# A change to a kernel

A Trainium2 kernel in raw Bass. Each change is traced through the code before it is run; then its result is given, and at the end why.

## The kernel

This version passes the check below. Parts that the changes do not touch are left out, as marked.

~~~python
from contextlib import ExitStack
import concourse.bass as bass
from concourse import mybir
P = 128
F32 = mybir.dt.float32
BF16 = mybir.dt.bfloat16
F16 = mybir.dt.float16
I32 = mybir.dt.int32
ALU = mybir.AluOpType
ACT = mybir.ActivationFunctionType
X = mybir.AxisListType.X
BIG = 1.0e30
# ... lines 13 to 16 left out
def graph_layers(nc, x, xT, src, dst, etype, w0, w1, W, WT, attn_src, attn_dst, out):
    N, D = x.shape
    E = src.shape[0]
# ... lines 20 to 30 left out
    BLK = -(-STEPS // P)
# ... lines 32 to 39 left out
    BK = NT // 2
    SPAN = 2 * P
    KR = BLK * P
    FULLR = E // KR
    PP = 4
    TB = PP * BLK
    NBT = -(-(-(-E // KR)) // PP)
    HC = P // 2
    WW = (TB * P + BK * (2 * HC - 2)) // HC
# ... lines 49 to 53 left out
    MASKED = 18
    EARLY = BK - MASKED
    WIDE_AT, WAB_AT = 20, 28
    assert WW <= P and COLS <= KR and OH <= 512 and E <= P * KR and NP_ * 512 < 2 ** 24
# ... lines 58 to 70 left out
    with ExitStack() as ctx:
# ... lines 72 to 77 left out
        region = sb("region", [P, RW], F32)
# ... lines 79 to 92 left out
        bucket_row = sb("bucket_row", [1, KR], I32)
        wab = sb("wab", [P, DC, 2 * RH], F32)
        job_row = sb("job_row", [1, 32], I32)
        ps = ctx.enter_context(nc.psum_tensor("ps", [P, 8, 512], F32))
        def view(base, at, *shape):
            n = 1
            for s in shape:
                n *= s
            v = base[:, at:at + n]
            names = "abcd"[:len(shape)]
            if len(shape) > 1:
                v = v.rearrange(f"p ({' '.join(names)}) -> p {' '.join(names)}",
                                **{k: s for k, s in zip(names, shape)})
            return v
        GA = 13312
        src_i = view(region, 0, KR).bitcast(I32)
        dst_i = view(region, KR, KR).bitcast(I32)
        loc_i = view(region, 2 * KR, KR).bitcast(I32)
        bt = view(region, 3 * KR, KR)
        v_row = view(region, 4 * KR, KR)
        q_row = view(region, 5 * KR, KR)
        inside = view(region, 6 * KR, KR)
        far = [view(region, (9 + n) * KR, KR) for n in range(2)]
        o = 11 * KR
        earlier, batch_first, batch_past = [view(region, o + P * n, P) for n in range(3)]; o += 3 * P
        wide = view(region, o, 8 * PP, 2 * BK); o += 16 * PP * BK
        jumps = view(region, o, 8 * PP, BK)
        before = view(region, o, BK, BK)
        col_upto = view(region, o + BK * BK, BLK, BK); o += 8 * PP * BK
        assert BK * BK + BLK * BK <= 8 * PP * BK
        cnt, cols_f, key, col_at, col_128, new_f, wins_to, base, start, rank, col_end = \
            [view(region, o + BK * n, BK) for n in range(11)]; o += 11 * BK
        cols_i = view(region, o, BK).bitcast(I32); o += BK
        ends_i = view(region, o, 2, BK).bitcast(I32); o += 2 * BK
        ends_f = view(region, o, 2, BK); o += 2 * BK
        wd = view(region, o, 2, BK); o += 2 * BK
        col_of = view(region, o, BLK, BK); o += BLK * BK
        assert o <= GA and P // PP == 8 * PP
        it_i = view(region, 8 * KR, KR).bitcast(I32)
        def view16(base, at, *shape):
            n = 1
            for d in shape:
                n *= d
            assert n % 2 == 0
            flat = base[:, at:at + n // 2].bitcast(F16)
            names = "abcd"[:len(shape)]
            return flat.rearrange(f"p ({' '.join(names)}) -> p {' '.join(names)}", **{k: d for k, d in zip(names, shape)})
        S_c = [view16(region, COLS // 2 * n, COLS) for n in range(2)]
        halves = [view16(region, 2 * KR + 2 * HC * n, 2, 2, HC) for n in range(2)]
        part_i = view(region, 2 * KR, KR).bitcast(I32)
        v_high, v_low = [view16(region, KR + KR // 2 * n, KR) for n in range(2)]
        same = [view16(region, 3 * KR + HC * TB // 2 * n, TB // 2, HC, 2) for n in range(2)]
        w_h, p_h = [view16(region, 5 * KR + KR // 2 * n, KR) for n in range(2)]
        grid_p = view16(region, 6 * KR, HC, 2)
        grid_w = view16(region, 7 * KR, WW, 2)
        assert HC * TB <= 2 * KR and TB % 2 == 0 and HC <= KR and WW <= KR and COLS <= KR and 4 * HC <= KR
        q_i = view(region, 9 * KR, KR).bitcast(I32)
        w_f = view(region, 10 * KR, KR)
        masks = [view(region, GA + KR // 2 * t, KR // 2).bitcast(BF16) for t in range(BK)]
# ... lines 152 to 158 stand in the diff
        y_idx = view(edge_z, o, COLS).bitcast(I32); o += COLS
        y_local = view(edge_z, o, COLS); o += COLS
        w01 = view(edge_z, o, DC, 2 * D); o += 2 * DC * D
        x_t = [view(edge_z, o + 2 * DC * P * n, DC, 2 * P) for n in range(2)]; o += 4 * DC * P
        y_two = [view(edge_z, o + 2 * D * n, 2, D) for n in range(2)]; o += 4 * D
        misc = view(nodes, NT * D, NT * H)
        w_i = view(edge_z, o, KR).bitcast(I32); o += KR
        p_i = view(edge_z, o, KR).bitcast(I32); o += KR
        v_col = view(edge_z, o, KR).bitcast(I32); o += KR
        assert o <= ZW
        w_nat = view(nodes, NT * D - R * DC * D, R, DC, D)
        sums0 = view(nodes, 0, NT * D)
        o = 0
        step_f = view(region, o, BLK, 4 * P)
        rows_i = view(region, o, 3, BLK, P).bitcast(I32); o += 3 * BLK * P
        firsts = view(region, o, KP); o += KP
        at_f = o
        rows_f = view(region, o, BLK, 4 * P); o += BLK * 4 * P
        cmp = view(region, o, KP); o += KP
        o = at_f
        dm = view(region, o, BLK, P + 1); o += BLK * (P + 1)
        valid = view(region, o, BLK, P); o += BLK * P
        kl_rows = view(region, o, BLK, KW); o += BLK * KW
        near_bf = view(region, o, BLK * P // 2).bitcast(BF16).rearrange("p (b e) -> p b e", b=BLK); o += BLK * P // 2
        near = view(region, o, BLK, P); o += BLK * P
        step_local = view(region, o, BLK, P); o += BLK * P
        square = view(region, o, 2).bitcast(I32); o += 2
        links_c = view(region, 0, 2, B)
        links_x = view(region, 2 * B, 2, H, SLOTS)
        prep_end = o
        assert at_f + BLK * 5 * P <= prep_end - BLK * P
        kf = misc[:, 16:24]
        jfi = misc[:, 32:40].bitcast(I32)
        cf = misc[:, 40:48]
        i_f = misc[:, 48:56]
        j_f = misc[:, 56:64]
        j128 = misc[:, 64:72]
        i_i = misc[:, 72:80].bitcast(I32)
        j_i = misc[:, 80:88].bitcast(I32)
        b_f = misc[:, 88:96]
        acol = misc[:, 96:96 + 2 * DC].rearrange("p (a c) -> p a c", a=2)
        hsel = misc[:, 104:108]
        tmp4 = misc[:, 112:116]
        four_i = misc[:, 128:256].bitcast(I32)
        pt_i = misc[:, 256:257].bitcast(I32)
        blk = misc[:, 264:264 + DC * 2 * H].rearrange("p (c n) -> p c n", c=DC)
        goes_f = misc[:, 192:192 + 8 * PP]
        goes_i = misc[:, 224:224 + 8 * PP].bitcast(I32)
        col_i = misc[:, 296:296 + 8 * PP].bitcast(I32)
        odd_i = misc[:, 328:328 + 8 * PP].bitcast(I32)
        goes_col = misc[:, 360:360 + 8 * PP]
        sides = misc[:, 128:128 + 16 * PP].rearrange("p (s k) -> p s k", s=2)
        o = prep_end
        wT_sb = view(region, o, DC, R * D); o += DC * R * D
        x_two = [view(region, o + 2 * D * h, 2, D) for h in range(2)]; o += 4 * D
        h_out = view(region, o, R, AW); o += R * AW
        h_rows = [h_out] + [view(region, o + R * AW * n, R, AW) for n in range(2)]
        assert 2 * R * AW <= 4 * D * RING
# ... lines 217 to 261 left out
                  [view(edge_z, 4864 + 2 * D * h, 2, D) for h in range(6)]; o += 4 * D
        assert 12 * D <= NT * RH
        assert o <= 4864
        o = 0
        den = view(region, o, NT, H); o += NT * H
        rden = view(region, o, NT, H); o += NT * H
        res = [view(region, o + 2 * D * h, 2, D) for h in range(8)]; o += 16 * D
        fin = [view(region, o + D * h, D) for h in range(8)]; o += 8 * D
        minus_mean = [view(region, o + 2 * h, 2) for h in range(4)]; o += 8
        shift = [view(region, o + 2 * h, 2) for h in range(4)]; o += 8
        moments_at = [view(region, o + 4 * h, 2, 2) for h in range(4)]; o += 16
        veps_at = [view(region, o + 2 * h, 2) for h in range(4)]; o += 8
        rstd_at = [view(region, o + 2 * h, 2) for h in range(4)]; o += 8
        names = """pads_set edges_in acol_in w_in iotas setup sort_ps sort_in y_ps y_done y_kept bt_made masked counted v_made
            wd_made cells_made scans summed wp_made split_made grids_made at_made at_filled win_v win_a moved halves_made s_near s_made
            o_ps y_ready segs0 sel0_near sel0_made added0 pool_turns rows_stored firsts_made step_rows steps_stored
            tables_ps tables_out local_out lasts_io near_kept firsts_io kl_kept links_io links_made wT_in relu_made
            stats_made stats_seen aggr_made veps_made rstd_made xn_made xt_ps xts_made unit_made unit_copied h_stored jobs_made
            begun mask_made st_near st_made b_made prod_made bsel_made z_made zl_made turned sloped run_made
            hm_made lev_ps lev_in swept picked_made fore_made drop_made carry_kept peaked shifted factors fm_made fm_ps
            scaled exps w_turned w_ready aparts sel_made acc_zero msgs segs added den_made rden_made res_made sum_made
            x2_ps fin_made""".split()
        (pads_set, edges_in, acol_in, w_in, iotas, setup, sort_ps, sort_in, y_ps, y_done, y_kept, bt_made, masked,
         counted, v_made, wd_made, cells_made, scans, summed, wp_made, split_made, grids_made, at_made, at_filled, win_v, win_a, moved,
         halves_made, s_near, s_made, o_ps, y_ready, segs0, sel0_near, sel0_made, added0, pool_turns, rows_stored,
         firsts_made, step_rows, steps_stored, tables_ps, tables_out, local_out, lasts_io, near_kept, firsts_io,
         kl_kept, links_io, links_made, wT_in, relu_made, stats_made, stats_seen, aggr_made, veps_made, rstd_made,
         xn_made, xt_ps, xts_made, unit_made, unit_copied, h_stored, jobs_made, begun, mask_made, st_near, st_made,
         b_made, prod_made, bsel_made, z_made, zl_made, turned, sloped, run_made, hm_made, lev_ps, lev_in, swept,
         picked_made, fore_made, drop_made, carry_kept, peaked, shifted, factors, fm_made, fm_ps, scaled, exps,
         w_turned, w_ready, aparts, sel_made, acc_zero, msgs, segs, added, den_made, rden_made, res_made, sum_made,
         x2_ps, fin_made) = [sem(n) for n in names]
        xt_in = [sem(f"xt_in{h}") for h in range(2)]
        y_stored = [sem(f"y_stored{h}") for h in range(2)]
        x1_kept = [sem(f"x1_kept{h}") for h in range(2)]
        near_in = [sem(f"near_in{h}") for h in range(2)]
        kl_in = [sem(f"kl_in{h}") for h in range(2)]
        links_in = [sem(f"links_in{h}") for h in range(2)]
        x1_in = [sem(f"x1_in{h}") for h in range(8)]
        stored = [sem(f"stored{h}") for h in range(4)]
        gath0 = [sem(f"gath_first{s}") for s in range(RING)]
        gath = [[sem(f"gath{s}{q}") for q in range(4)] for s in range(4)]
        block = ctx.enter_context(nc.Block())
        ds = bass.ds
        ITN = NT // 2
        assert NT % 2 == 0
        SU = {}
        PS = {"counts": 1, "v": 2, "wide": 2, "wab": 7, "q": 8, "bucket": 9}
        IN = {"v": 2, "wide": 6, "wab": 7, "q": 9, "w_f": 10, "bucket": 12, "cells": 12}
        def in_pairs(eng, first, end, body):
            with eng.Fori(0, (end - first) // 2) as i:
                for n in range(first, first + 2):
                    body(2 * i + n, n % 2, i + n // 2)
            if (end - first) % 2:
                body(end - 1, (end - 1) % 2, (end - 1) // 2)
        def is_batch(b):
            return not isinstance(b, int) or 0 <= b < NB
        def in_batches(body):
# ... lines 320 to 331 stand in the diff
        NU = 10 * (BK - 1) + 6
        def done_at(t):
            return -(-(min(t + 1, BK - 1) * USED // (BK - 1)) // 4) - 1
        def turn_at(t):
            return done_at(t) + (9 if t < BK - 1 else 13)
        LATE = 25
        assert all(done_at(t) < NG for t in range(BK)) and done_at(BK - 2) == NG - 1
        def unit_at(t, k):
            return done_at(t) + (10 if t < BK - 1 else 19) + 9 * k // 10
        def units_of(t):
            return [(h, q) for h in range(2) for q in range(5) if t < BK - 1 or h == 0 or q == 4]
        @block.vector
        def _(v):
            n = [0]
            def do(ins):
                n[0] += 1
                ins.then_inc(setup, 1)
                v.wait_ge(setup, n[0])
            v.memset(src_i, NT * P).then_inc(pads_set, 1)
            v.memset(dst_i, 0).then_inc(pads_set, 1)
            v.memset(minus_half[:, :], -0.5).then_inc(pads_set, 1)
            v.wait_ge(iotas, 2)
            do(v.tensor_copy(iota_c, it_i[:, 0:COLS]))
            do(v.tensor_copy(iota_row[:, :], it_i[:, 0:P]))
            do(v.tensor_copy(iota_n[:, :], it_i[:, 0:SPAN]))
            do(v.tensor_copy(part[:, :], pt_i))
            do(v.tensor_copy(iota8[:, :], it_i[:, 0:R]))
            do(v.tensor_scalar(four_i, it_i[:, 0:P], PP // 2, PP // 2, ALU.logical_shift_right, ALU.logical_shift_left))
            SU["iotas"] = n[0]
            do(v.tensor_scalar(ident[:, :], iota_row[:, :], part[:, 0:1], None, ALU.is_equal))
            do(v.memset(ones[:, :], 1.0))
            do(v.tensor_scalar(earlier, iota_row[:, :], part[:, 0:1], None, ALU.is_gt))
            do(v.tensor_copy(batch_first, four_i))
            do(v.tensor_scalar(batch_past, batch_first, float(PP), part[:, 0:1], ALU.add, ALU.is_gt))
            do(v.tensor_scalar(batch_first, batch_first, part[:, 0:1], None, ALU.is_gt))
            for b in range(BLK):
                last = v.tensor_scalar(kf[:, b:b + 1], part[:, 0:1], float(P * b), None, ALU.add)
            do(last)
            v.wait_ge(edges_in, 16 * 6)
            do(v.tensor_scalar(loc_i, src_i, 8, None, ALU.logical_shift_right))
            v.tensor_copy(bt, loc_i).then_inc(bt_made, 1)
            v.wait_ge(bt_made, 1)
            for t in range(MASKED):
                v.tensor_scalar(masks[t], bt, float(t), 0.0, ALU.is_equal, ALU.add,
                                accum_out=cnt[:, t:t + 1]).then_inc(masked, 1)
            do(v.tensor_scalar(loc_i, src_i, SPAN - 1, None, ALU.bitwise_and))
            do(v.scalar_tensor_tensor(out=v_row, in0=dst_i, scalar=512.0, in1=loc_i, op0=ALU.mult, op1=ALU.add))
            do(v.tensor_scalar(inside, bt, float(BK), None, ALU.is_lt))
            v.scalar_tensor_tensor(out=v_row, in0=v_row, scalar=1.0, in1=inside, op0=ALU.add,
                                   op1=ALU.mult).then_inc(v_made, 1)
            v.wait_ge(v_made, 1)
            v.wait_ge(acol_in, 32)
            do(v.memset(blk, 0.0))
            for h in range(H // DC):
                do(v.tensor_scalar(hsel[:, h:h + 1], part[:, 0:1], float(HD * h), None, ALU.is_ge))
                do(v.tensor_scalar(tmp4[:, h:h + 1], part[:, 0:1], float(HD * (h + 1)), None, ALU.is_lt))
            do(v.tensor_tensor(hsel[:, 0:4], hsel[:, 0:4], tmp4[:, 0:4], ALU.mult))
            for c in range(DC):
# ... lines 390 to 423 left out
            v.wait_ge(masked, MASKED)
            v.wait_ge(counted, BK - MASKED)
# ... lines 426 to 431 left out
            for t in range(BK):
                if t == 1:
                    v.wait_ge(sort_in, IN["v"])
                if t >= 2:
                    v.wait_ge(summed, t)
                v.tensor_tensor_scan(ranks[t % 2], ones[:, 0:1].to_broadcast([P, KR]), masks[t], start[:, t:t + 1],
                                     ALU.mult, ALU.add).then_inc(scans, 1)
                if t >= 1:
                    put(t - 1)
            put(BK - 1)
            v.wait_ge(sort_in, IN["wide"])
            do(v.scalar_tensor_tensor(out=jumps, in0=wide[:, :, 0:BK], scalar=part[:, 0:1], in1=wide[:, :, BK:2 * BK],
                                      op0=ALU.is_le, op1=ALU.mult))
            do(v.tensor_reduce(goes_f, jumps, X, ALU.add))
            do(v.tensor_scalar(goes_i, goes_f, part[:, 0:1], None, ALU.add))
            do(v.tensor_scalar(col_i, goes_i, 1, None, ALU.logical_shift_right))
            do(v.tensor_scalar(odd_i, goes_i, 1, None, ALU.bitwise_and))
            do(v.tensor_copy(goes_col, col_i))
            SU["goes"] = n[0]
            do(v.tensor_copy(sides[:, 1, :], odd_i))
            do(v.tensor_scalar(sides[:, 0, :], sides[:, 1, :], -1.0, 1.0, ALU.mult, ALU.add))
            v.tensor_scalar(part_i, v_col, 11, 4, ALU.logical_shift_right, ALU.logical_shift_left).then_inc(split_made, 1)
            v.tensor_scalar(v_col, v_col, 2047, None, ALU.bitwise_and).then_inc(split_made, 1)
            v.wait_ge(split_made, 2)
            v.tensor_copy(v_high, part_i).then_inc(split_made, 1)
            v.tensor_scalar(v_low, v_col, 2.0 ** -7, None, ALU.mult).then_inc(split_made, 1)
            v.wait_ge(sort_in, IN["q"])
            v.tensor_scalar(w_i, q_i, 6, None, ALU.logical_shift_right).then_inc(wp_made, 1)
            v.tensor_scalar(p_i, q_i, HC - 1, None, ALU.bitwise_and).then_inc(wp_made, 1)
            v.wait_ge(wp_made, 2)
            v.tensor_copy(p_h, p_i).then_inc(wp_made, 1)
            v.tensor_copy(w_h, w_i).then_inc(wp_made, 1)
            v.wait_ge(grids_made, 2)
            v.wait_ge(split_made, 4)
            v.wait_ge(wp_made, 4)
            def rows_of(row, k, n):
                return row[:, TB * k:TB * k + TB].rearrange("p (t b) -> p t b", b=2).unsqueeze(2).to_broadcast([P, TB // 2, n, 2])
            def grid(row, n):
                return row.unsqueeze(1).to_broadcast([P, TB // 2, n, 2])
            def places_of(k):
                v.tensor_tensor(same[k % 2], grid(grid_p, HC), rows_of(p_h, k, HC), ALU.is_equal).then_inc(at_made, 1)
            def values_of(k):
                v.wait_ge(at_made, k + 1)
                if k >= 3:
                    v.wait_ge(moved, k - 2)
                v.tensor_tensor(at[k % 3][:, 0, :, :, :], same[k % 2], rows_of(v_high, k, HC), ALU.mult).then_inc(at_filled, 1)
                v.tensor_tensor(at[k % 3][:, 1, :, :, :], same[k % 2], rows_of(v_low, k, HC), ALU.mult).then_inc(at_filled, 1)
            def windows_of(k):
                if k >= 4:
                    v.wait_ge(moved, k - 3)
                v.tensor_tensor(win[k % 4], grid(grid_w, WW), rows_of(w_h, k, WW), ALU.is_equal).then_inc(win_v, 1)
            def halves_of(k):
                v.wait_ge(moved, k + 1)
                if k >= 2:
                    v.wait_ge(o_ps, k - 1)
                v.tensor_tensor(halves[k % 2][0:WW, :, :, :],
                                ps[0:WW, 2 + k % 2, 0:2 * HC].rearrange("p (v n) -> p v n", v=2).unsqueeze(2)
                                .to_broadcast([WW, 2, 2, HC]),
# ... lines 490 to 495 stand in the diff
                    places_of(k + 1)
                if k + 1 < NBT and not on_scalar(k + 1):
                    windows_of(k + 1)
                if k:
                    halves_of(k - 1)
                if k == 1:
                    do(v.tensor_tensor(col_of, col_at.unsqueeze(1).to_broadcast([P, BLK, BK]),
                                       kf[:, 0:BLK].unsqueeze(2).to_broadcast([P, BLK, BK]), ALU.is_le))
                    do(v.tensor_tensor(col_upto, col_end.unsqueeze(1).to_broadcast([P, BLK, BK]),
                                       kf[:, 0:BLK].unsqueeze(2).to_broadcast([P, BLK, BK]), ALU.is_gt))
                    do(v.tensor_tensor(col_of, col_of, col_upto, ALU.mult))
                    do(v.tensor_tensor(col_of, col_of, iota_row[:, 0:BK].unsqueeze(1).to_broadcast([P, BLK, BK]), ALU.mult))
                    do(v.tensor_reduce(b_f[:, 0:BLK], col_of, X, ALU.add))
                    SU["bucket"] = n[0]
                if k == 3:
                    do(v.tensor_tensor(before[0:1, :, :], rank[0:1, :].unsqueeze(1).to_broadcast([1, BK, BK]),
                                       iota_row[0:1, 0:BK].unsqueeze(2).to_broadcast([1, BK, BK]), ALU.is_equal))
                    do(v.tensor_tensor(before[0:1, :, :], before[0:1, :, :],
                                       iota_row[0:1, 0:BK].unsqueeze(1).to_broadcast([1, BK, BK]), ALU.mult))
                    do(v.tensor_reduce(key[0:1, :], before[0:1, :, :], X, ALU.add))
                    v.tensor_copy(job_row[0:1, 0:BK], key[0:1, :]).then_inc(jobs_made, 1)
            halves_of(NBT - 1)
            for h in range(2):
                v.wait_ge(sort_in, IN["cells"] + h + 1)
                v.tensor_scalar(y_idx[:, h * OH:(h + 1) * OH], cells_i[:, h * OH:(h + 1) * OH], 9, None,
                                ALU.logical_shift_right).then_inc(y_ready, 1)
            v.wait_ge(y_ready, 2)
            do(v.tensor_scalar(cells_i, cells_i, 511, None, ALU.bitwise_and))
            v.tensor_scalar(y_local, cells_i, -1.0, None, ALU.add).then_inc(y_ready, 1)
            def pad_rows():
                for a, pad in enumerate((int(NO_NODE), 0, 0)):
                    v.memset(rows_i[:, a, FULL, :], pad).then_inc(pads_set, 1)
            def edge_rows():
                v.wait_ge(edges_in, 16 * 15)
                for a in range(3):
                    last = v.tensor_copy(rows_f[:, :, a * P:(a + 1) * P], rows_i[:, a, :, :])
                do(last)
                do(v.scalar_tensor_tensor(out=rows_f[:, :, 3 * P:4 * P], in0=rows_f[:, :, P:2 * P], scalar=float(R),
                                          in1=rows_f[:, :, 2 * P:3 * P], op0=ALU.mult, op1=ALU.add))
                SU["rows"] = n[0]
                do(v.tensor_scalar(jfi[:, 0:BLK], rows_i[:, 0, :, 0], 7, None, ALU.logical_shift_right))
                do(v.tensor_copy(cf[:, 0:BLK], jfi[:, 0:BLK]))
                for b in range(BLK):
                    last = v.tensor_scalar(cf[:, b:b + 1], cf[:, b:b + 1], part[:, 0:1], float(P * b), ALU.add, ALU.add)
                do(last)
                SU["firsts"] = n[0]
            def step_tiles():
                v.wait_ge(firsts_made, 1)
                do(v.tensor_copy(firsts, ps[:, 6:8, :].rearrange("p a n -> p (a n)")[:, 0:KP]))
            def step_tiles_of(b):
                do(v.tensor_scalar(cmp[:, 1:ET], firsts[:, 1:ET], kf[:, b:b + 1], None, ALU.is_le))
                do(v.tensor_reduce(i_f[:, b:b + 1], cmp[:, 1:ET], X, ALU.add))
                if b == BLK - 1:
                    do(v.tensor_tensor(j_f[:, 0:BLK], kf[:, 0:BLK], i_f[:, 0:BLK], ALU.subtract))
                    do(v.tensor_scalar(j128[:, 0:BLK], j_f[:, 0:BLK], float(P), None, ALU.mult))
                    do(v.tensor_copy(i_i[:, 0:BLK], i_f[:, 0:BLK]))
                    do(v.tensor_copy(j_i[:, 0:BLK], j_f[:, 0:BLK]))
                    SU["tiles"] = n[0]
# ... lines 554 to 900 left out
        def _(sp):
# ... lines 902 to 938 left out
            sp.dma_start(wT_sb, WT.rearrange("(c p) n -> p c n", p=P)).then_inc(wT_in, 16)
# ... lines 940 to 1133 left out
        def _(a):
            def by_blocks(row):
                return row.rearrange("p (t b) -> p b t", b=BLK)
            def keep_products(tile):
                par, h = tile // 2 % 2, tile % 2
                a.wait_ge(y_ps, tile + 1)
                if tile >= 4 and h == 0:
                    a.wait_ge(y_stored[par], 16 * ((tile // 2 - 2) // 2 + 1))
                a.copy(y_two[par][:, h, :], ps[:, tile % 2, 0:D]).then_inc(y_kept, 1)
                a.copy(sums0[:, tile * D:(tile + 1) * D], ps[:, tile % 2, D:2 * D]).then_inc(y_done, 1)
            keep_products(0)
            a.wait_ge(setup, SU["iotas"])
            a.wait_ge(bt_made, 1)
            for t in range(MASKED, BK):
                k = t - MASKED
                if k >= 2:
                    a.wait_ge(counted, k - 1)
                a.activation(far[k % 2], bt, ACT.Abs, bias=iota_row[:, t:t + 1], scale=-1.0).then_inc(s_near, 1)
                a.wait_ge(s_near, k + 1)
                a.activation(masks[t], far[k % 2], ACT.Relu, bias=ones[:, 0:1], scale=-1.0,
                             accum_out=cnt[:, t:t + 1]).then_inc(counted, 1)
                if k + 1 < EARLY:
                    keep_products(k + 1)
            a.wait_ge(sort_ps, PS["v"])
            for n, blocks in enumerate((slice(0, 4), slice(4, BLK))):
                a.copy(by_blocks(v_col)[:, blocks, :],
                       ps[:, 4 + n, 0:(blocks.stop - blocks.start) * P].rearrange("p (b t) -> p b t", t=P)).then_inc(sort_in, 1)
            for tile in range(EARLY, NT):
                keep_products(tile)
                if tile == WIDE_AT:
                    for n in range(4):
                        a.wait_ge(sort_ps, PS["wide"] + n + 1)
                        a.copy(wide[:, 8 * n:8 * n + 8, :],
                               ps[:, 6 + n % 2, 0:16 * BK].rearrange("p (k n) -> p k n", k=8)).then_inc(sort_in, 1)
                if tile == WAB_AT:
                    a.wait_ge(sort_ps, PS["wab"])
                    wps = ps[:, 6, 0:DC * 2 * RH].rearrange("p (c r a h) -> p c r a h", c=DC, r=R, a=2)
                    for c in range(DC):
                        a.copy(wab[:, c, 0:RH].rearrange("p (r h) -> p r h", r=R), wps[:, c, :, 0, :])
                        last = a.copy(wab[:, c, RH:2 * RH].rearrange("p (h r) -> p r h", r=R), wps[:, c, :, 1, :])
                    last.then_inc(sort_in, 1)
            a.copy(grid_p, iota_row[:, 0:HC].unsqueeze(2).to_broadcast([P, HC, 2])).then_inc(grids_made, 1)
            a.copy(grid_w, iota_row[:, 0:WW].unsqueeze(2).to_broadcast([P, WW, 2])).then_inc(grids_made, 1)
            a.wait_ge(sort_ps, PS["q"])
            for n, blocks in enumerate((slice(0, 4), slice(4, BLK))):
                a.copy(by_blocks(q_i)[:, blocks, :],
                       ps[:, 6 + n, 0:(blocks.stop - blocks.start) * P].rearrange("p (b t) -> p b t", t=P)).then_inc(sort_in, 1)
            a.wait_ge(wp_made, 2)
            a.copy(w_f, w_i).then_inc(sort_in, 1)
            a.wait_ge(sort_in, IN["w_f"])
            def windows_of(k):
                if k >= 4:
                    a.wait_ge(moved, k - 3)
                to = win[k % 4]
                for j in range(TB):
                    last = a.activation(to[:, j, :], iota_row[:, 0:WW], ACT.Abs, bias=w_f[:, TB * k + j:TB * k + j + 1],
                                        scale=-1.0)
                last.then_inc(s_near, 1)
                a.wait_ge(s_near, BK - MASKED + k // 4 + 1 + max(k - 2, 0))
                a.activation(to, to, ACT.Relu, bias=ones[:, 0:1], scale=-1.0).then_inc(win_a, 1)
            def columns_of(k):
# ... lines 1195 to 1207 stand in the diff
                    a.copy(bucket_row[0:1, 0:512], ps[0:1, 0, :]).then_inc(sort_in, 1)
                    a.copy(bucket_row[0:1, 512:KR], ps[0:1, 1, 0:KR - 512]).then_inc(sort_in, 1)
            a.wait_ge(o_ps, NBT)
            for h in range(2):
                a.activation(cells_i[:, h * OH:(h + 1) * OH], ps[:, 4 + h, 0:OH], ACT.Copy, scale=128.0).then_inc(sort_in, 1)
            a.wait_ge(y_ready, 3)
            def column_one_hots(c):
                if c >= SEL:
                    a.wait_ge(segs0, 4 * (c - SEL) + 4)
                for u in range(4):
                    last = a.activation(sel0[c % SEL][:, u, :], iota_n[:, :], ACT.Abs,
                                        bias=y_local[:, 4 * c + u:4 * c + u + 1], scale=-1.0)
                last.then_inc(sel0_near, 1)
                a.wait_ge(sel0_near, c + 1)
                a.activation(sel0[c % SEL].rearrange("p u n -> p (u n)"), sel0[c % SEL].rearrange("p u n -> p (u n)"), ACT.Relu,
                             bias=ones[:, 0:1], scale=-1.0).then_inc(sel0_made, 1)
            def turned_tables(b):
                a.wait_ge(tables_ps, b + 1)
                cols = slice(b * P, b * P + P)
                a.copy(type_t[:, cols], ps[:, 6, 0:P])
                a.copy(idx_t[:, cols], ps[:, 6, P:2 * P]).then_inc(tables_out, 1)
            a.wait_ge(jobs_made, 1)
            table_regs = [a.alloc_register(f"table_job{k}") for k in range(BK - 1)]
            a.load(table_regs, job_row[0:1, 0:BK - 1])
            jobs = [a.snap(r, min_val=0, max_val=BK - 2) for r in table_regs] + [BK - 1]
            LONE = 2 * min(t for t in range(BK) if unit_at(t, 0) >= NG) - 1
            def copy_nodes(t):
                a.wait_ge(xt_ps, t + 1)
                a.copy(xts[t % 2], ps[:, 7, :].rearrange("p (h c n) -> p h c n", h=2, c=DC)).then_inc(xts_made, 1)
            def copy_unit(t, n, h, q):
                bank = 4 + n % 2
                tile = 2 * t + h
                own = h_rows[max(tile - LONE, 0) % 3]
                a.wait_ge(unit_made, n + 1)
                if q < 4:
                    if q == 0 and tile <= LONE:
                        a.wait_ge(h_stored, 16 * tile)
                    elif q == 0:
                        a.wait_ge(segs0, COLS)
                    a.copy(own[:, 2 * q:2 * q + 2, 0:D],
                           ps[:, bank, :].rearrange("p (r n) -> p r n", r=2)).then_inc(unit_copied, 1)
                elif 2 * t + h < NT - 1:
                    a.copy(b_sb[:, ds(jobs[t] * (2 * RH) + h * RH, RH)], ps[:, bank, RH:2 * RH])
                    a.copy(own[:, :, D:AW],
                           ps[:, bank, 0:RH].rearrange("p (r n) -> p r n", r=R)).then_inc(unit_copied, 1)
                    a.wait_ge(unit_copied, n + 1)
                    if tile > LONE:
                        a.wait_ge(h_stored, 16 * tile)
                    a.dma_start(ha_d[ds(jobs[t] * (2 * P) + h * P, P), :],
                                own.rearrange("p r w -> p (r w)")).then_inc(h_stored, 16)
                else:
                    a.copy(b_sb[:, ds(jobs[t] * (2 * RH) + h * RH, RH)], ps[:, bank, RH:2 * RH]).then_inc(unit_copied, 1)
            unit = 0
            for c in range(NG + LATE + 1):
                if c < NG:
                    column_one_hots(c)
                if AT["turn"] < c <= AT["turn"] + 2 * BLK and (c - AT["turn"]) % 2 == 0:
                    turned_tables((c - AT["turn"]) // 2 - 1)
# ... lines 1266 to 1334 left out
        def _(t):
# ... lines 1336 to 1352 left out
            t.wait_ge(masked, MASKED)
            t.wait_ge(counted, BK - MASKED)
# ... lines 1355 to 1386 left out
            def move(k):
# ... lines 1388 to 1393 left out
                for j in range(TB):
                    mm = t.matmul(ps[0:WW, 2 + k % 2, 0:2 * HC], lhsT=win[k % 4][:, j, :] if on_scalar(k) else win[k % 4][:, j // 2, :, j % 2],
                                  rhs=at[k % 3][:, :, j // 2, :, j % 2],
                                  start=(j == 0), stop=(j == TB - 1))
                mm.then_inc(moved, 1)
            def settle(k):
                t.wait_ge(halves_made, k + 1)
                t.wait_ge(s_made, k + 1)
                for n in range(2):
                    for h in range(2):
                        mm = t.matmul(ps[:, 4 + h, 0:OH], lhsT=halves[k % 2][0:WW, n, :, :].rearrange("p s n -> p (s n)"),
                                      rhs=S_c[k % 2][0:WW, h * OH:(h + 1) * OH], start=(k == 0 and n == 0),
                                      stop=(k == NBT - 1 and n == 1))
                mm.then_inc(o_ps, 1)
            for k in range(NBT):
                move(k)
                if k == 1:
                    t.wait_ge(setup, SU["bucket"])
                    t.wait_ge(y_done, NT)
                    for b in range(BLK):
                        mm = t.matmul(ps[0:1, b // 4, (b % 4) * P:(b % 4) * P + P], lhsT=b_f[:, b:b + 1], rhs=ident[:, :],
                                      start=True, stop=True)
                    mm.then_inc(sort_ps, 1)
                if k:
                    settle(k - 1)
            settle(NBT - 1)
            t.wait_ge(sort_in, IN["bucket"])
            def sum_columns(c):
                t.wait_ge(gath0[c % RING], 64 * (c // RING + 1))
                t.wait_ge(sel0_made, c + 1)
                for u in range(4):
                    if c:
                        t.wait_ge(added0, 4 * (c - 1) + u + 1)
                    for h in range(2):
                        mm = t.matmul(ps[:, u, h * D:(h + 1) * D], lhsT=sel0[c % SEL][:, u, h * P:(h + 1) * P],
                                      rhs=rows0[c % RING][:, u, :], start=True, stop=True)
                    mm.then_inc(segs0, 1)
            def first_edges():
                t.wait_ge(setup, SU["firsts"])
                for b in range(BLK):
                    mm = t.matmul(ps[:, 6 + b // 4, (b % 4) * P:(b % 4) * P + P], lhsT=cf[:, b:b + 1].to_broadcast([P, P]),
                                  rhs=ident[:, :], start=True, stop=True)
                mm.then_inc(firsts_made, 1)
            def turn_tables(b):
                t.wait_ge(setup, SU["local"])
                if b >= 1:
                    t.wait_ge(tables_out, b)
                    t.wait_ge(local_out, b)
                for n in range(2):
                    t.transpose(ps[:, 6, n * P:n * P + P], step_f[:, b, (n + 2) * P:(n + 3) * P], ident[:, :])
                t.transpose(ps[:, 6, 2 * P:3 * P], step_local[:, b, :], ident[:, :]).then_inc(tables_ps, 1)
            def turn_nodes(job):
                par = job % 2
                t.wait_ge(xn_made, 2 * job + 2)
                if job:
                    t.wait_ge(xts_made, job)
                for h in range(2):
                    for c in range(DC):
                        mm = t.transpose(ps[:, 7, (h * DC + c) * P:(h * DC + c + 1) * P],
                                         xn[par][:, h, c * P:(c + 1) * P], ident[:, :])
                mm.then_inc(xt_ps, 1)
            def table_unit(job, n, h, q):
                par = job % 2
                t.wait_ge(xts_made, job + 1)
                if n >= 2:
                    t.wait_ge(unit_copied, n - 1)
                for c in range(DC):
                    if q < 4:
                        mm = t.matmul(ps[:, 4 + n % 2, :], lhsT=xts[par][:, h, c, :],
                                      rhs=wT_sb[:, c, 512 * q:512 * q + 512], start=(c == 0), stop=(c == DC - 1))
                    else:
                        mm = t.matmul(ps[:, 4 + n % 2, 0:2 * RH], lhsT=xts[par][:, h, c, :], rhs=wab[:, c, :],
                                      start=(c == 0), stop=(c == DC - 1))
                mm.then_inc(unit_made, 1)
            t.wait_ge(wT_in, 16)
            unit = 0
            for c in range(NG + LATE):
                if c < NG:
                    sum_columns(c)
                if c == AT["firsts"]:
                    first_edges()
                if AT["turn"] < c <= AT["turn"] + 2 * BLK and (c - AT["turn"]) % 2 == 1:
                    turn_tables((c - AT["turn"]) // 2)
                for job in range(BK):
                    if c == turn_at(job):
                        turn_nodes(job)
                    for k, (h, q) in enumerate(units_of(job)):
                        if c == unit_at(job, k):
                            table_unit(job, unit, h, q)
                            unit += 1
            assert unit == NU
            t.wait_ge(tables_out, BLK)
            t.wait_ge(local_out, BLK)
            t.wait_ge(steps_stored, 32)
            t.wait_ge(added0, COLS)
            t.wait_ge(unit_copied, NU)
            t.wait_ge(begun, 1)
            t.sem_inc(segs, 64)
            tile_regs = [t.alloc_register(f"score_tile{k}") for k in range(B)]
            def tiles_of(b, half):
                regs = tile_regs[8 * half:8 * half + 8]
                t.load(regs, tile_row[0:1, ds(B * b + 8 * half, 8)])
                return [t.snap(r, min_val=0, max_val=NT - 1) for r in regs]
            def destination_scores(b, q):
                t.wait_ge(st_made, 4 * b + q + 1)
                if b and q % 2 == 0:
                    t.wait_ge(prod_made, 2 * b - 1 + q // 2)
                tile = halves_at[b, q // 2][4 * (q % 2):4 * (q % 2) + 4]
                for u in range(4):
                    at_col = RH * (4 * (q % 2) + u)
                    mm = t.matmul(ps[:, 5 + q // 2, at_col:at_col + RH], lhsT=st[q][:, u, :],
                                  rhs=b_sb[:, ds(tile[u] * RH, RH)], start=True, stop=True)
                mm.then_inc(b_made, 1)
            def factor_rows(b):
                t.wait_ge(fm_made, b + 1)
                t.wait_ge(sel_made, 4 * b + 1)
                t.wait_ge(added, B * b + 1)
                t.matmul(ps[:, 0, AW:AW + H], lhsT=sel[0][:, 0, :], rhs=fm, start=True, stop=True).then_inc(fm_ps, 1)
            def sum_edges(b, q):
                if q == 0:
                    t.wait_ge(w_ready, b + 1)
                t.wait_ge(msgs, 4 * b + q + 1)
                t.wait_ge(sel_made, 4 * b + q + 1)
                for u in range(4):
                    t.wait_ge(added, B * b + 4 * q + u + 1)
                    t.matmul(ps[:, u, 0:AW], lhsT=sel[q][:, u, :], rhs=rows[b % 4][:, 4 * q + u, :],
                             start=True, stop=True).then_inc(segs, 1)
            halves_at = {}
            def batch(i):
                h = i % 2
                p, c, a, o, ahead = is_batch(i + 1), is_batch(i), is_batch(i - 1), is_batch(i - 2), is_batch(i + 2)
                if p:
                    destination_scores(i + 1, 2)
                if a:
                    t.wait_ge(exps, i)
                    if i >= 2:
# ... lines 1530 to 1593 left out
~~~

## The check

Each version is built for the chip and then run in the instruction-level simulator with its race detector on. The run must end, and the outputs must be finite and agree with the reference within bounds. A version can fail by a data race, a semaphore race, a deadlock, NaN or inf, wrong values, a read of memory that it has not written, or a refusal by the build. The simulator fills memory that was never written with NaN and refuses most reads of bytes that still belong to an earlier tile.

## Change 1, to the kernel above

~~~diff
--- before.py
+++ after.py
@@ -152,7 +152,8 @@
         iota_c = view(region, RW - COLS, COLS)
         cells_i = iota_c.bitcast(I32)
         assert BK * KR // 2 <= RW - GA - COLS and 2 * COLS <= 2 * KR
-        win = [view16(region, GA, TB, WW)] + [view16(region, GA + TB * WW // 2 * n, TB // 2, WW, 2) for n in range(1, 4)]
+        win = [view16(region, GA + TB * WW // 2 * n, TB, WW) if n == 2 else
+               view16(region, GA + TB * WW // 2 * n, TB // 2, WW, 2) for n in range(4)]
         at = [view16(region, GA + 2 * TB * WW + TB * HC * n, 2, TB // 2, HC, 2) for n in range(3)]
         assert GA + 2 * TB * WW + 3 * TB * HC <= RW - COLS
         o = 0
@@ -320,12 +321,12 @@
             for i in range(-2, NB + 2):
                 body(i)
         def on_scalar(k):
-            return k % 4 == 0
+            return k % 4 == 2
         def window_ready(eng, k):
             if on_scalar(k):
                 eng.wait_ge(win_a, k // 4 + 1)
             else:
-                eng.wait_ge(win_v, k - k // 4)
+                eng.wait_ge(win_v, k + 1 - (k + 2) // 4)
         AT = {"pads": 0, "rows": 3, "firsts": 4, "tiles": 5, "gather": 19, "local": 22, "turn": 22, "edges": 26,
               "borders": 31, "whole": 36, "links": 43}
         USED = (E + BK * (P - 1)) // P
@@ -490,6 +491,7 @@
                                 sides[0:WW, :, k].unsqueeze(1).unsqueeze(3).to_broadcast([WW, 2, 2, HC]),
                                 ALU.mult).then_inc(halves_made, 1)
             places_of(0)
+            windows_of(0)
             for k in range(NBT):
                 values_of(k)
                 if k + 1 < NBT:
@@ -1195,13 +1197,13 @@
                 if k >= 2:
                     a.wait_ge(o_ps, k - 1)
                 a.activation(S_c[k % 2], iota_c, ACT.Abs, bias=goes_col[:, k:k + 1], scale=-1.0).then_inc(s_near, 1)
-                a.wait_ge(s_near, BK - MASKED + k + 1 + (k + 6) // 4)
+                a.wait_ge(s_near, BK - MASKED + k + 2 + k // 4)
                 a.activation(S_c[k % 2], S_c[k % 2], ACT.Relu, bias=ones[:, 0:1], scale=-1.0).then_inc(s_made, 1)
             a.wait_ge(setup, SU["goes"])
-            windows_of(0)
+            windows_of(2)
             for k in range(NBT):
                 columns_of(k)
-                if k % 4 == 1 and k + 3 < NBT:
+                if k % 4 == 3 and k + 3 < NBT:
                     windows_of(k + 3)
                 if k == 2:
                     a.wait_ge(sort_ps, PS["bucket"])
~~~

### Trace

1. Hunks in order.
 - `win`: the `[TB, WW]` layout moves from slot 0 to slot 2; the other three get the paired layout. Sizes are unchanged.
 - `on_scalar`: `k % 4 == 0` becomes `k % 4 == 2`. `window_ready`: the `win_v` target becomes `k + 1 - (k + 2) // 4`.
 - Vector: `windows_of(0)` is added after `places_of(0)`.
 - Scalar: the `s_near` target in `columns_of` becomes `BK - MASKED + k + 2 + k // 4`; the prologue calls `windows_of(2)`; the later calls move to `k % 4 == 3`.

2. Layout. Does the matmul read each slot in its written shape? `move` takes `win[k % 4][:, j, :] if on_scalar(k)`, otherwise `[:, j // 2, :, j % 2]`. For k = 2, 6, 10 the slot is 2, whose view is `TB, WW`, and Scalar writes `to[:, j, :]`. For k = 0, 1, 3 the views are paired and Vector writes them with `grid(grid_w, WW)`. Each slot still takes TB*WW/2 words, so nothing grows. Consistent.

3. Vector count. Vector makes windows 0, 1, 3, 4, 5, 7. Targets: k=0 gives 1-0 = 1; k=1 gives 2; k=3 gives 4-1 = 3; k=4 gives 5-1 = 4; k=7 gives 8-2 = 6. Each equals that window's position in the sequence. `win_a` for k=2 is 1 and for k=6 is 2, again matching.

4. The new `windows_of(0)` on Vector reads `grid_w` and `w_h`. The lines `v.wait_ge(grids_made, 2)` and `v.wait_ge(wp_made, 4)` stand before it. It overwrites mask bytes at GA, which Vector's scans read; those scans precede on Vector, and the `goes` chain comes after them. Any PE use of the masks would lie in omitted lines, so it is not checked. For k=4 the wait is `moved` >= 1, so slot 0 is free by then.

5. Scalar count inside `windows_of`. Let EARLY = BK - MASKED, which is what the mask loop puts on `s_near` (one per t). Target: EARLY + k//4 + 1 + max(k-2, 0).
 - k=2, first call: target EARLY+1, and it is the first increment.
 - k=6, called after columns 0..3: 1 window + 4 columns + itself = 6; target 1+1+4 = 6.
 - k=10: 2 + 8 + 1 = 11; target 2+1+8 = 11.
 These agree.

6. Scalar count inside `columns_of`, target EARLY + k + 2 + k//4.
 - k=0: window 2 and column 0 make 2; target 2.
 - k=3: 1 window + 4 columns = 5; target 5.
 - k=4 with window 6 issued: 2 + 5 = 7; target 7.
 Middle trips agree. The target at k=4 presumes window 6, yet its call is guarded: `if k % 4 == 3 and k + 3 < NBT`. Does the tail keep the presumption?

7. Tail. With NBT = 4m+1 or 4m+2, the trip k = 4m-1 tests 4m+2 < NBT, which is false, so window 4m+2 is skipped. Column 4m still runs. Its target is 4m + 2 + m = 5m+2 past EARLY. Increments by then: m windows (2, 6, ..., 4m-2) and 4m+1 columns, 5m+1 in all. One short. For NBT = 4m+3 or 4m+4 the window is issued and the counts agree. So NBT mod 4 decides.

8. NBT is not printed as a number, but the passing version limits it. Its target was EARLY + k + 1 + (k+6)//4, with window 0 issued in the prologue and windows 4, 8 issued at k % 4 == 1 under `k + 3 < NBT`. For NBT=4: windows 0 only, columns 0, 1, 2 make 4, while column 2's target is 2+1+2 = 5; it would hang. For NBT=7: at k=6 the target is 6+1+3 = 10 against 2+7 = 9; it would hang. For NBT=5: column 4 needs 4+1+2 = 7 and has 2+5 = 7. For NBT=6: column 5 needs 8 and has 2+6 = 8. So the passing run requires NBT congruent to 1 or 2 mod 4.

9. Could NBT be 1 or 2, with m = 0? `bucket_row` is copied only at `k == 2`, and PE waits `t.wait_ge(sort_in, IN["bucket"])`; `jobs_made` comes only at `k == 3` on Vector, and Scalar waits on it. So NBT is at least 4, hence at least 5, and m >= 1.

10. Effect with NBT=5: column 4 waits for EARLY+7 with EARLY+6 reached. No later printed increment of `s_near` exists, and Scalar, whose next instructions stand behind this wait, cannot supply one. `s_made` stays at 4, so PE's `settle(4)` waits on `t.wait_ge(s_made, k + 1)` = 5; `o_ps` never reaches NBT. NBT=6 stops at the same column.

11. Weighing: layouts, `win_v` and `win_a` counts and the new Vector window close. The last group's `s_near` target counts a window the guard skips, for every NBT the earlier version permits. The forecast is a hang on Scalar, on every schedule, before any output is stored.

Verdict before the run: it deadlocks (chance of passing: 4 in 100).

### Result

The version deadlocked.

~~~text
DeadlockException: Deadlock detected!
simulate(): machine quiescent with 22 timeline(s) still parked — deadlock:
  core 0 I-24905: parked on SemWait { wait: SyncWait { sync_type: semaphore, id: 100, ant_name: Some("pads_set"), wait_mode: sem_ge_imm, wait_value: Some(6), wait_reg: None }, receive_overhead_ns: 0 }
  core 0 I-25492: parked on SemWait { wait: SyncWait { sync_type: semaphore, id: 131, ant_name: Some("y_ready"), wait_mode: sem_ge_imm, wait_value: Some(1), wait_reg: None }, receive_overhead_ns: 8 }
  core 0 I-28732: parked on SemWait { wait: SyncWait { sync_type: semaphore, id: 128, ant_name: Some("s_near"), wait_mode: sem_ge_imm, wait_value: Some(44), wait_reg: None }, receive_overhead_ns: 8 }
  core 0 I-35841: parked on SemWait { wait: SyncWait { sync_type: semaphore, id: 129, ant_name: Some("s_made"), wait_mode: sem_ge_imm, wait_value: Some(29), wait_reg: None }, receive_overhead_ns: 29 }
[cut]
~~~

## Trying a fix

Step 7 found it. The `s_near` wait for 44 (I-28732) is column 28 with `EARLY` = 7: only 43 increments exist, as window 30 is skipped. I-35841's `s_made` 29 is `settle(28)`. The target must count only issued windows, at most `(NBT + 1) // 4`.

~~~diff
--- before.py
+++ after.py
@@ -1198,5 +1198,5 @@
                     a.wait_ge(o_ps, k - 1)
                 a.activation(S_c[k % 2], iota_c, ACT.Abs, bias=goes_col[:, k:k + 1], scale=-1.0).then_inc(s_near, 1)
-                a.wait_ge(s_near, BK - MASKED + k + 2 + k // 4)
+                a.wait_ge(s_near, BK - MASKED + k + 1 + min(k // 4 + 1, (NBT + 1) // 4))
                 a.activation(S_c[k % 2], S_c[k % 2], ACT.Relu, bias=ones[:, 0:1], scale=-1.0).then_inc(s_made, 1)
             a.wait_ge(setup, SU["goes"])
~~~

Windows 2, 6, ... below `NBT` number `(NBT + 1) // 4`, so column 28 now waits for 7 + 29 + 7 = 43, its own increment included; earlier targets stay. `win_v` closes too: 22 at window 28. The remaining risk is a race the hang hid; Vector's earlier write of slot 0 over mask bytes is not one, since it ran before the stuck wait. Vector already wrote slot 1 and `at` over masks behind the same waits, so a race there looks unlikely. Chance of passing: 90 in 100.

The patched version passed the check.

The pass confirms the count: column 28 now waits for 43 and the tail ends (the patched version was not run on a chip). The patch cures the fault. It adds no order, since each target equals the increments that Scalar has issued by then, and it keeps the whole change. No race showed, which speaks for the early `windows_of(0)` only within this run. No other printed target needs mending. The 43 above are the increments that can come before the stuck wait: with `NBT` = 30 column 29 would add a 44th, but Scalar would reach it only behind that wait.

## Why change 1 failed

The rule comes from the code: a wait for more increments than can come before it never ends. Before the change, `(k + 6) // 4` rose at `k % 4 == 2`. With NBT 29 or 30, column 28 wanted 28 + 1 + 8 = 37 past the masks and had eight windows plus 29 columns; the ninth window was first wanted at k = 30, beyond the loop. A chip would hang too (not run).

The trace in hindsight. Step 7 decided it: with m = 7 its 5m + 2 against 5m + 1 is the run's shortfall of one. Step 8 correctly derived from the earlier version's target that NBT leaves remainder 1 or 2 modulo 4, and 29 or 30 fits. Step 10 worked the example NBT=5; the stuck column in the run was 28. Step 4 left open whether PE reads the masks, resting on left-out lines. The patched version, which keeps the early `windows_of(0)`, passed the simulator's race check, which settles nothing about the chip.

To carry over. When a semaphore's wait target counts work that is issued ahead under a bound such as `k + 3 < NBT`, recount increments against the target in the last, partial group for every remainder of the trip count, and use the passing version's own target to find which remainders are possible.
